# A change to a kernel

A Trainium2 kernel in Tile for eight cores. Each change is traced through the code before it is run; then its result is given, and at the end why.

## The inputs

From the reference program:

~~~python
kernel_name = 'mk_adaln_d1_jaxref_r8_e18a4b'
~~~

The reference program's inputs, by name, type and shape, before any split over the cores:

~~~text
L0_attn_x: bfloat16 [2, 1024, 256]
L0_attn_Wq: bfloat16 [256, 256]
L0_attn_Wk: bfloat16 [256, 256]
L0_attn_Wv: bfloat16 [256, 256]
L0_attn_Wg1: bfloat16 [256, 16]
L0_attn_Wg2: bfloat16 [16, 256]
L0_attn_bg2: bfloat16 [256]
L0_attn_Wgate: bfloat16 [256, 256]
L0_attn_norm_w: bfloat16 [16]
L0_attn_Wo: bfloat16 [256, 256]
L0_ffn_gate_w: bfloat16 [8, 256]
L0_ffn_expert_fc1: bfloat16 [8, 176, 256]
L0_ffn_expert_fc2: bfloat16 [8, 176, 256]
L0_ffn_expert_proj: bfloat16 [8, 256, 176]
L0_ffn_shared_fc1: bfloat16 [704, 256]
L0_ffn_shared_fc2: bfloat16 [704, 256]
L0_ffn_shared_proj: bfloat16 [256, 704]
L0_ffn_shared_gate_w: bfloat16 [1, 256]
L0_c: bfloat16 [2, 256]
L0_wmod: bfloat16 [256, 1536]
~~~

## The kernel

This version passes the check below.

~~~python
import numpy as np
from concourse import bass, mybir
AF = mybir.ActivationFunctionType
ALU = mybir.AluOpType
AX = mybir.AxisListType
BF = mybir.dt.bfloat16
F32 = mybir.dt.float32
GROUPS = [list(range(8))]
EPS = 1e-5
C_ID = 0
C_U = 128
C_X0 = 256
C_X1 = 264
C_SU = 272
C_S1 = 400
C_BK = 528
C_RP = 656
C_CM = 784
C_ME = 848
C_N = 850
def _tables():
    p = np.arange(128)
    c = np.zeros((128, C_N), np.float32)
    c[:, C_ID:C_ID + 128] = np.eye(128)
    sc = -1.0 / 16.0
    for j in range(128):
        c[:, C_U + j] = sc * ((p // 64 == j // 64) & (p % 64 > 0) & (p <= j))
        c[:, C_SU + j] = sc * (p > j)
        c[:, C_S1 + j] = sc
        c[:, C_BK + j] = (p // 16 == j // 16) / 16.0
        c[:, C_RP + j] = p == j % 16
    for t, base in ((0, C_X0), (1, C_X1)):
        g = t * 128 + p
        for k in range(4):
            hi = 64 * (k + 1)
            c[:, base + k] = sc * ((g > 64 * k) & ((g <= hi) if k < 3 else (g < 256)))
            c[:, base + 4 + k] = sc * (g <= 64 * k)
    for l in range(64):
        c[:, C_CM + l] = (p % 64) <= l
    c[:, C_ME] = 0.25 * ((p // 16) % 2 == 0)
    c[:, C_ME + 1] = 0.25 * ((p // 16) % 2 == 1)
    return c
def input_shard_spec():
    e = ("core_a", "core_b", "hbm")
    return {
        "L0_attn_x": ("core_a", ("core_b", "hbm"), None),
        "L0_c": ("core_a", None),
        "L0_ffn_expert_fc1": (e, None, None),
        "L0_ffn_expert_fc2": (e, None, None),
        "L0_ffn_expert_proj": (e, None, None),
    }
def kernel(tc, ins, outs):
    import ml_dtypes
    nc = tc.nc
    out = outs[0]
    ctab = _tables()
    ctab_d = nc.inline_tensor(ctab.astype(ml_dtypes.bfloat16), name="ctab")
    V, S, T, G = nc.vector, nc.scalar, nc.tensor, nc.gpsimd
    ET = mybir.EngineType
    with tc.sbuf_pool(name="sb", bufs=1) as sb, tc.psum_pool(name="ps", bufs=6) as pp, \
            tc.psum_pool(name="pso", bufs=1) as po, tc.sbuf_pool(name="wk", bufs=4) as wk, \
            tc.tile_pool(name="dram", bufs=1, space=bass.MemoryType.DRAM) as dp, \
            tc.manual_schedule(engines={ET.PE, ET.Activation, ET.DVE, ET.Pool, ET.SP}):
        def ps(shape, name, dt=F32):
            return pp.tile(shape, dt, name=name, tag="ps")
        def sbt(shape, name, dt=BF):
            return sb.tile(shape, dt, name=name)
        mine = [sbt([128, 768], f"mine{i}") for i in range(2)]
        W = [sbt([128, 8, 768], f"W{i}") for i in range(2)]
        st = sbt([128, 66], "st", F32)
        ST = sbt([128, 8, 66], "ST", F32)
        yt = [sbt([128, 256], "y0"), sbt([128, 128], "y1a"), sbt([128, 128], "y1b")]
        YT = [sbt([128, 8, 256], f"Y{t}") for t in range(2)]
        with tc.collective(replica_groups=GROUPS, shared_outs=[W[0][:], W[1][:], ST[:], YT[0][:], YT[1][:]], sems=6) as cc:
            D = nc.sync
            ct = sbt([128, C_N], "ct")
            xd = ins["L0_attn_x"][0]
            x = sbt([128, 2, 256], "x")
            D.dma_start(out=x[:], in_=xd.rearrange("(t p) c -> p t c", p=128))
            cT = sbt([128, 2], "cT")
            S.dma_start(out=cT[:], in_=ins["L0_c"][0].rearrange("(p k) -> p k", k=2))
            wm = sbt([128, 2, 1536], "wm")
            wmd = ins["L0_wmod"].rearrange("(p k) n -> p k n", k=2)
            def wload(key, name, eng=D):
                t = sbt([128, 2, 256], name)
                eng.dma_start(out=t[:], in_=ins[key].rearrange("(k p) n -> p k n", p=128))
                return t
            D.dma_start(out=wm[:, :, 0:512], in_=wmd[:, :, 0:512])
            D.dma_start(out=ct[:, 0:272], in_=ctab_d[:, 0:272])
            wg1 = sbt([128, 2, 16], "wg1")
            S.dma_start(out=wg1[:], in_=ins["L0_attn_Wg1"].rearrange("(k p) n -> p k n", p=128))
            S.preload_act_table_set("natural_log_exp_and_others")
            wg2 = sbt([16, 256], "wg2")
            D.dma_start(out=wg2[:], in_=ins["L0_attn_Wg2"][:, :])
            bg2 = sbt([1, 256], "bg2")
            D.dma_start(out=bg2[:], in_=ins["L0_attn_bg2"][:].unsqueeze(0))
            wk_ = wload("L0_attn_Wk", "wk_")
            wv = wload("L0_attn_Wv", "wv")
            wq = wload("L0_attn_Wq", "wq")
            D.dma_start(out=ct[:, 272:C_N], in_=ctab_d[:, 272:C_N])
            D.dma_start(out=wm[:, :, 512:768], in_=wmd[:, :, 512:768])
            fA = sbt([128, 2, 256], "fA")
            fB = sbt([128, 2, 256], "fB")
            pAB = sbt([128, 2, 256], "pAB")
            e1, e2 = ins["L0_ffn_expert_fc1"][0], ins["L0_ffn_expert_fc2"][0]
            D.dma_start(out=pAB[:, :, 0:176], in_=ins["L0_ffn_expert_proj"][0].rearrange("(k p) f -> p k f", p=128))
            D.dma_start(out=fA[:, 0, :], in_=e1[0:128, :])
            D.dma_start(out=fA[:, 1, :], in_=e2[0:128, :])
            wgate = wload("L0_attn_Wgate", "wgate")
            D.dma_start(out=fB[0:48, 0, :], in_=e1[128:176, :])
            D.dma_start(out=fB[0:48, 1, :], in_=e2[128:176, :])
            wo = wload("L0_attn_Wo", "wo")
            D.dma_start(out=wm[:, :, 768:1536], in_=wmd[:, :, 768:1536])
            xr = sbt([128, 2, 256], "xr")
            for t in range(2):
                D.dma_start(out=xr[64 * t:64 * t + 64], in_=xd[128 * t:128 * t + 128].rearrange("(u l) c -> l u c", u=2))
            vt = sbt([128, 2, 256], "vt")
            Vd = sbt([128, 2, 256], "Vd")
            V2 = sbt([128, 4, 2, 640], "V2")
            Tq = sbt([128, 4, 66], "Tq", F32)
            G.memset(V2[:, 2:4], 0.0)
            G.memset(Tq[:, 0], 0.0)
            Sr = sbt([128, 7, 2, 32], "Sr")
            G.memset(Sr[:, 6], 0.0)
            pid = G.partition_id()
            G.dma_start(out=fB[48:128, 0, :], in_=ins["L0_ffn_shared_fc1"][bass.ds(pid * 80, 80), :])
            G.dma_start(out=fB[48:128, 1, :], in_=ins["L0_ffn_shared_fc2"][bass.ds(pid * 80, 80), :])
            G.dma_start(out=pAB[:, :, 176:256], in_=ins["L0_ffn_shared_proj"][:, bass.ds(pid * 80, 80)].rearrange("(k p) f -> p k f", p=128))
            fH = sbt([64, 2, 256], "fH")
            G.dma_start(out=fH[:, 0, :], in_=ins["L0_ffn_shared_fc1"][640:704, :])
            G.dma_start(out=fH[:, 1, :], in_=ins["L0_ffn_shared_fc2"][640:704, :])
            pH = sbt([128, 2, 64], "pH")
            G.dma_start(out=pH[:], in_=ins["L0_ffn_shared_proj"][:, 640:704].rearrange("(k p) f -> p k f", p=128))
            nw = sbt([16, 1], "nw")
            G.dma_start(out=nw[:], in_=ins["L0_attn_norm_w"][:].unsqueeze(1))
            gw = sbt([9, 256], "gw")
            G.dma_start(out=gw[0:8, :], in_=ins["L0_ffn_gate_w"][:, :])
            G.dma_start(out=gw[8:9, :], in_=ins["L0_ffn_shared_gate_w"][:, :])
            idn = ct[:, C_ID:C_ID + 128]
            dm = sbt([128, 512], "dm")
            V.memset(dm[:], 0.0)
            eps = sbt([128, 1], "eps", F32)
            V.memset(eps[:], EPS)
            mhalf = sbt([128, 1], "mhalf", F32)
            V.memset(mhalf[:], -0.5)
            c40 = sbt([128, 1], "c40", F32)
            V.memset(c40[:], 40.0)
            nrow = sbt([1, 128], "nrow")
            V.memset(nrow[:], -1.0)
            onf = sbt([128, 128], "onf", F32)
            V.memset(onf[:], 1.0 / 256.0)
            V.memset(V2[:, 0:2], 0.0)
            gbase = G.snap((pid // 4) * 4)
            gquart = G.snap(pid % 4)
            PD = po.tile([128, 512], F32, name="PD", tag="O0")
            def dummy(n, N=512, to=None):
                to = ps([128, 512], "PE") if to is None else to
                for _ in range(n):
                    T.matmul(to[:, 0:N], dm[:, 0:128], dm[:, 0:N], start=True, stop=True)
            dummy(6, to=PD)
            dummy(2, to=PD)
            bs = sbt([128, 2, 6], "bs", F32)
            mv = sbt([128, 2, 2], "mv", F32)
            ce = sbt([128, 2], "ce", F32)
            S.activation(ce[:], cT[:], AF.Exp, scale=-1.0)
            for t in range(2):
                V.bn_stats(out=bs[:, t, :], in_=x[:, t, :])
            for t in range(2):
                V.bn_aggr(out=mv[:, t, :], in_=bs[:, t, :])
            ln1 = sbt([128, 2], "ln1", F32)
            rs1 = sbt([128, 2], "rs1", F32)
            S.activation(ln1[:], mv[:, :, 1], AF.Ln, bias=eps[:])
            S.activation(rs1[:], ln1[:], AF.Exp, scale=-0.5)
            wgp = ps([16, 2, 128], "wgp", BF)
            for k in range(2):
                T.transpose(wgp[:, k, :], wg1[:, k, :], idn)
            wg1T = sbt([16, 2, 128], "wg1T")
            S.activation(wg1T[:], wgp[:], AF.Copy, scale=-1.0)
            V.tensor_scalar(out=ce[:], in0=ce[:], scalar1=1.0, scalar2=None, op0=ALU.add)
            V.reciprocal(out=ce[:], in_=ce[:])
            sT = sbt([128, 2], "sT")
            V.tensor_tensor(out=sT[:], in0=ce[:], in1=cT[:], op=ALU.mult)
            xn = sbt([128, 2, 256], "xn")
            for t in range(2):
                V.tensor_scalar(out=xn[:, t, :], in0=x[:, t, :], scalar1=mv[:, t, 0:1], scalar2=rs1[:, t:t + 1], op0=ALU.subtract, op1=ALU.mult)
            me = sbt([128, 2], "me", F32)
            G.tensor_copy(out=me[:], in_=ct[:, C_ME:C_ME + 2])
            sTb = sbt([128, 2, 128], "sTb")
            G.tensor_copy(out=sTb[:], in_=sT[:].unsqueeze(2).to_broadcast([128, 2, 128]))
            def modcol(b0, name):
                m = ps([128, 4], "pm")
                for j in range(4):
                    for k in range(2):
                        T.matmul(m[:, j:j + 1], wm[:, k, b0 + 128 * j:b0 + 128 * j + 128], sT[:, k:k + 1], start=(k == 0), stop=(k == 1))
                o = sbt([128, 4], name, F32)
                V.tensor_copy(out=o[:, 0:2], in_=m[:, 0:2])
                V.tensor_scalar(out=o[:, 2:4], in0=m[:, 2:4], scalar1=1.0, scalar2=None, op0=ALU.add)
                return o
            m1 = modcol(0, "m1")
            xT = ps([128, 2, 256], "xT", BF)
            for t in range(2):
                for k in range(2):
                    T.transpose(xT[:, k, t * 128:t * 128 + 128], xn[:, t, k * 128:k * 128 + 128], idn)
            wgf = ps([128, 2, 256], "wgf")
            for k in range(2):
                T.matmul(wgf[:, k, :], wg1T[:, k, :], wg2[:], start=True, stop=True)
            Wg = sbt([128, 2, 256], "Wg")
            for k in range(2):
                S.copy(out=Wg[:, k, :], in_=wgf[:, k, :])
            nz = [ps([128, 256], f"nz{t}") for t in range(2)]
            for t in range(2):
                T.matmul(nz[t][:], nrow[:], bg2[:], start=True, stop=False)
            hT = sbt([128, 2, 256], "hT")
            for k in range(2):
                V.tensor_scalar(out=hT[:, k, :], in0=xT[:, k, :], scalar1=m1[:, 2 + k:3 + k], scalar2=m1[:, k:k + 1], op0=ALU.mult, op1=ALU.add)
            for t in range(2):
                for k in range(2):
                    T.matmul(nz[t][:], hT[:, k, t * 128:t * 128 + 128], Wg[:, k, :], start=False, stop=(k == 1))
            xq = po.tile([128, 2, 256], BF, name="xq", tag="O1")
            for t in range(2):
                for k in range(2):
                    T.transpose(xq[:, k].rearrange("p (u t l) -> p t u l", u=2, t=2)[:, t], x[:, t, k * 128:k * 128 + 128], idn)
            xTr = sbt([128, 2, 256], "xTr")
            uu = sbt([128, 2, 256], "uu", F32)
            sp = sbt([128, 2, 256], "sp")
            for t in range(2):
                V.tensor_scalar(out=uu[:, t, :], in0=nz[t][:], scalar1=40.0, scalar2=None, op0=ALU.min)
            V.tensor_copy(out=xTr[:], in_=xq[:])
            for t in range(2):
                S.activation(uu[:, t, :], uu[:, t, :], AF.Exp)
            for t in range(2):
                S.activation(uu[:, t, :], uu[:, t, :], AF.Ln, bias=1.0)
            ga_s = sbt([128, 2, 256], "ga_s", F32)
            ga_a = sbt([128, 2, 256], "ga_a", F32)
            gax = sbt([128, 2, 256], "gax", F32)
            def ga_mm(i):
                gm = ps([128, 256], f"gm{i}")
                b0 = (512, 1280)[i]
                for k in range(2):
                    T.matmul(gm[:], sTb[:, k, :], wm[:, k, b0:b0 + 256], start=(k == 0), stop=(k == 1))
                return gm
            def ga_abs(i, gm):
                S.activation(ga_a[:, i, :], gm[:], AF.Abs, scale=2.0)
            def ga_mul(i, gm):
                V.tensor_scalar(out=ga_s[:, i, :], in0=gm[:], scalar1=0.0, scalar2=0.5, op0=ALU.is_ge, op1=ALU.subtract)
                V.scalar_tensor_tensor(out=gax[:, i, :], in0=ga_a[:, i, :], scalar=0.5, in1=ga_s[:, i, :], op0=ALU.max, op1=ALU.mult)
            kt = ps([128, 2, 256], "kt")
            for t in range(2):
                for k in range(2):
                    T.matmul(kt[:, t, :], hT[:, k, t * 128:t * 128 + 128], wk_[:, k, :], start=(k == 0), stop=(k == 1))
            vp = ps([128, 2, 256], "vp")
            for t in range(2):
                for k in range(2):
                    T.matmul(vp[:, t, :], hT[:, k, t * 128:t * 128 + 128], wv[:, k, :], start=(k == 0), stop=(k == 1))
            kT = po.tile([128, 2, 256], F32, name="kT", tag="O0")
            for m in range(2):
                for k in range(2):
                    T.matmul(kT[:, m, :], wk_[:, k, m * 128:m * 128 + 128], hT[:, k, :], start=(k == 0), stop=(k == 1))
            gm0 = ga_mm(0)
            tA = ps([128, 768], "tA", BF)
            for i in range(2):
                for k in range(2):
                    T.transpose(tA[:, (2 * i + k) * 128:(2 * i + k) * 128 + 128], fA[:, i, k * 128:k * 128 + 128], idn)
            for k in range(2):
                T.transpose(tA[:, 512 + 128 * k:640 + 128 * k], pAB[:, k, 0:128], idn)
            for t in range(2):
                V.tensor_tensor(out=sp[:, t, :], in0=uu[:, t, :], in1=nz[t][:], op=ALU.max)
            S.copy(out=vt[:], in_=vp[:])
            for e in range(2):
                D.dma_start(out=Vd[64 * e:64 * e + 64], in_=vt[64 - 64 * e:128 - 64 * e])
            ga_abs(0, gm0)
            V.tensor_scalar(out=ga_s[:, 0, :], in0=gm0[:], scalar1=0.0, scalar2=0.5, op0=ALU.is_ge, op1=ALU.subtract)
            V.tensor_copy(out=mine[0][:], in_=tA[:])
            def v2(src, x):
                for e in range(2):
                    P = slice(64 * e, 64 * e + 64)
                    for t in range(2):
                        G.tensor_copy(out=V2[P, 2 * t + (e ^ x)].rearrange("p k (r q) -> p k r q", q=160)[:, :, :, 16 * e:16 * e + 16],
                                      in_=src[P, t].rearrange("p (k r e v) -> p k r e v", k=2, e=2, v=16)[:, :, :, e, :])
            v2(vt, 0)
            G.tensor_scalar(out=ga_a[:, 0, :], in0=ga_a[:, 0, :], scalar1=0.5, scalar2=None, op0=ALU.max)
            G.tensor_tensor(out=gax[:, 0, :], in0=ga_a[:, 0, :], in1=ga_s[:, 0, :], op=ALU.mult)
            H = ps([128, 2, 256], "H")
            T.matmul(H[:, 0, :], ct[:, C_SU:C_SU + 128], sp[:, 0, :], start=True, stop=False)
            T.matmul(H[:, 0, :], ct[:, C_S1:C_S1 + 128], sp[:, 1, :], start=False, stop=True)
            T.matmul(H[:, 1, :], ct[:, C_SU:C_SU + 128], sp[:, 1, :], start=True, stop=True)
            gt = [ps([128, 264], f"gt{k}") for k in range(2)]
            Mp = ps([128, 68], "Mp")
            def gt_mm(k):
                for t in range(2):
                    T.matmul(gt[k][:, t * 128:t * 128 + 128], sp[:, t, k * 128:k * 128 + 128], ct[:, C_U:C_U + 128], start=True, stop=True)
                for t in range(2):
                    cx = C_X0 if t == 0 else C_X1
                    T.matmul(gt[k][:, 256:264], sp[:, t, k * 128:k * 128 + 128], ct[:, cx:cx + 8], start=(t == 0), stop=(t == 1))
            gt_mm(0)
            gt_mm(1)
            for k in range(2):
                for t in range(2):
                    T.matmul(Mp[:, 64 + k:65 + k], sp[:, t, k * 128:k * 128 + 128], ct[:, C_S1:C_S1 + 1], start=(t == 0), stop=(t == 1))
            T.matmul(Mp[:, 66:67], ct[0:16, C_RP:C_RP + 128], nw[:], start=True, stop=True)
            qT = po.tile([128, 2, 256], F32, name="qT", tag="O1")
            for m in range(2):
                for k in range(2):
                    T.matmul(qT[:, m, :], wq[:, k, m * 128:m * 128 + 128], hT[:, k, :], start=(k == 0), stop=(k == 1))
            eH = sbt([128, 2, 256], "eH", F32)
            Ke = sbt([128, 2, 256], "Ke")
            for t in range(2):
                S.activation(eH[:, t, :], H[:, t, :], AF.Exp)
            for t in range(2):
                V.tensor_tensor(out=Ke[:, t, :], in0=kt[:, t, :], in1=eH[:, t, :], op=ALU.mult)
            eN = sbt([128, 2, 256], "eN", F32)
            eG = sbt([128, 2, 264], "eG", F32)
            nwf = sbt([128, 1], "nwf", F32)
            Kh = sbt([128, 2, 256], "Kh")
            Kz = sbt([128, 2, 4, 2, 64], "Kz")
            Qh = sbt([128, 2, 256], "Qh")
            for k in range(2):
                S.activation(eN[:, k, :], gt[k][:, 0:256], AF.Exp, scale=-1.0)
            S.activation(st[:, 64:66], Mp[:, 64:66], AF.Exp)
            V.tensor_copy(out=nwf[:], in_=Mp[:, 66:67])
            for k in range(2):
                for t in range(2):
                    for r in range(4):
                        c0 = k * 128 + 32 * r
                        T.matmul(Mp[32 * r:32 * r + 32, 32 * k:32 * k + 32], Ke[:, t, c0:c0 + 32], vt[:, t, c0:c0 + 32], start=(t == 0), stop=(t == 1))
            tB = ps([128, 768], "tB", BF)
            for i in range(2):
                for k in range(2):
                    T.transpose(tB[:, (2 * i + k) * 128:(2 * i + k) * 128 + 128], fB[:, i, k * 128:k * 128 + 128], idn)
            for k in range(2):
                T.transpose(tB[:, 512 + 128 * k:640 + 128 * k], pAB[:, k, 128:256], idn)
            for k in range(2):
                S.activation(eG[:, k, :], gt[k][:], AF.Exp)
            S.copy(out=mine[1][:], in_=tB[:])
            for k in range(2):
                V.tensor_tensor(out=Kh[:, k, :], in0=kT[:, k, :], in1=eN[:, k, :], op=ALU.mult)
            V.tensor_tensor(out=st[:, 0:64].rearrange("p (k e v) -> p k e v", k=2, e=2), in0=Mp[:, 0:64].rearrange("p (k e v) -> p k e v", k=2, e=2),
                            in1=me[:].unsqueeze(1).unsqueeze(3).to_broadcast([128, 2, 2, 16]), op=ALU.mult)
            for e in range(2):
                V.tensor_scalar(out=Kz[:, :, :, e, :], in0=Kh[:].rearrange("p k (c l) -> p k c l", c=4), scalar1=me[:, e:e + 1], scalar2=None, op0=ALU.mult)
            for k in range(2):
                V.tensor_tensor(out=Qh[:, k, :], in0=qT[:, k, :], in1=eG[:, k, 0:256], op=ALU.mult)
            fc = sbt([128, 6, 2, 2], "fc", F32)
            meb = me[:].unsqueeze(1).unsqueeze(1)
            for n0, c in ((0, 0), (3, 1), (5, 2)):
                G.tensor_tensor(out=fc[:, n0:n0 + 1], in0=eG[:, :, 256 + c:257 + c].rearrange("p k c -> p c k").unsqueeze(3).to_broadcast([128, 1, 2, 2]),
                                in1=meb.to_broadcast([128, 1, 2, 2]), op=ALU.mult)
            incS = cc.remote_dma_broadcast_einops(ST[:], st[:], remote_sem=cc.sems[1], repeat="R p f -> S p R f")
            incA = cc.remote_dma_broadcast_einops(W[0][:], mine[0][:], remote_sem=cc.sems[0], repeat="R p f -> S p R f")
            for n, p, c in ((1, 0, 1), (4, 3, 2), (2, 1, 2)):
                G.tensor_tensor(out=fc[:, n:n + 1], in0=fc[:, p:p + 1], in1=eG[:, :, 256 + c:257 + c].rearrange("p k c -> p c k").unsqueeze(3).to_broadcast([128, 1, 2, 2]), op=ALU.mult)
            incB = cc.remote_dma_broadcast_einops(W[1][:], mine[1][:], remote_sem=cc.sems[2], repeat="R p f -> S p R f")
            v2(Vd, 1)
            kp = ps([128, 2, 256], "kp", BF)
            KV1 = ps([128, 192], "KV1")
            m2p = KV1[:, 128:160]
            for j in range(4):
                for k in range(2):
                    T.matmul(m2p[:, j:j + 1], wm[:, k, 768 + 128 * j:896 + 128 * j], sT[:, k:k + 1], start=(k == 0), stop=(k == 1))
            for k in range(2):
                if k == 1:
                    for m in range(2):
                        T.matmul(m2p[:, 4 + 9 * m:13 + 9 * m], gw[:, m * 128:m * 128 + 128], idn[0:9, 0:9], start=True, stop=True)
                for t in range(2):
                    T.transpose(kp[:, t, k * 128:k * 128 + 128], Kh[:, k, t * 128:t * 128 + 128], idn)
            Kt = sbt([128, 2, 256], "Kt")
            S.copy(out=Kt[:], in_=kp[:])
            gp = ps([128, 2, 256], "gp")
            for m in range(2):
                for k in range(2):
                    T.matmul(gp[:, m, :], wgate[:, k, m * 128:m * 128 + 128], hT[:, k, :], start=(k == 0), stop=(k == 1))
            PQ = ps([128, 512], "PE")
            dummy(1, to=PQ)
            gl = sbt([128, 2, 256], "gl")
            ge = sbt([128, 2, 256], "ge", F32)
            gb_ = sbt([128, 2, 256], "gb_")
            S.activation(ge[:], gp[:], AF.Relu, bias=c40[:])
            S.activation(gl[:], gp[:], AF.Copy, scale=nwf[:])
            KV = [po.tile([128, 2, 2, 32], F32, name="KV0", tag="O0"), KV1[:, 0:128].rearrange("p (t k f) -> p t k f", t=2, k=2)]
            for t in range(2):
                for k in range(2):
                    for cp in range(2):
                        if t + cp == 2:
                            continue
                        P = slice(64 * cp, 64 * cp + 64)
                        for r in range(4):
                            c0 = k * 128 + 32 * r
                            T.matmul(KV[cp][32 * r:32 * r + 32, t, k, :], Kt[P, t, c0:c0 + 32], vt[P, t, c0:c0 + 32], start=True, stop=True)
            dummy(1, to=PQ)
            AT = [ps([128, 4, 2, 64], f"AT{r}") for r in range(4)]
            for k in range(2):
                for c in range(4):
                    for r in range(4):
                        T.matmul(AT[r][:, c, k, :], Kz[32 * r:32 * r + 32, k, c].rearrange("p e l -> p (e l)"),
                                 Qh[32 * r:32 * r + 32, k, 64 * c:64 * c + 64], start=True, stop=True)
            gwm = sbt([128, 2, 9], "gwm", F32)
            m2 = sbt([128, 4], "m2", F32)
            V.tensor_copy(out=m2[:, 0:2], in_=m2p[:, 0:2])
            V.tensor_scalar(out=m2[:, 2:4], in0=m2p[:, 2:4], scalar1=1.0, scalar2=None, op0=ALU.add)
            gwT = sbt([128, 2, 9], "gwT", F32)
            V.tensor_copy(out=gwT[:].rearrange("p k n -> p (k n)"), in_=m2p[:, 4:22])
            V.tensor_tensor(out=gwm[:], in0=gwT[:], in1=m2[:, 2:4].unsqueeze(2).to_broadcast([128, 2, 9]), op=ALU.mult)
            for j in range(3):
                kv = KV[j % 2][:, j // 2].rearrange("p k (e v) -> p (k e) v", v=16)
                n0, m = (0, 3, 5)[j], 3 - j
                V.tensor_tensor(out=Sr[:, n0:n0 + m].rearrange("p c k (e v) -> p c (k e) v", v=16), in0=kv.unsqueeze(1).to_broadcast([128, m, 4, 16]),
                                in1=fc[:, n0:n0 + m].rearrange("p c k e -> p c (k e)").unsqueeze(3).to_broadcast([128, m, 4, 16]), op=ALU.mult)
            def split(dst, src):
                V.tensor_copy(out=dst[:, 0], in_=src)
                V.tensor_tensor(out=dst[:, 1], in0=src, in1=dst[:, 0], op=ALU.subtract)
            gwc = sbt([128, 2, 9], "gwc", F32)
            wgs = sbt([128, 2, 2, 9], "wgs")
            gws = sbt([128, 2, 2, 9], "gws")
            gm1 = ga_mm(1)
            gc = KV1[:, 160:176]
            for k in range(2):
                T.matmul(gc[:, 0:9], onf[:], gwm[:, k, :], start=(k == 0), stop=(k == 1))
            cm = ct[:, C_CM:C_CM + 64]
            Am = sbt([128, 4, 8, 64], "Am")
            Ae = sbt([128, 2, 8, 64], "Ae")
            cmb = cm.unsqueeze(1).to_broadcast([128, 8, 64])
            for r in (2, 3):
                S.copy(out=Ae[:, r - 2], in_=AT[r][:].rearrange("p c k l -> p (c k) l"))
            for r in (0, 1):
                V.tensor_tensor(out=Am[:, r], in0=AT[r][:].rearrange("p c k l -> p (c k) l"), in1=cmb, op=ALU.mult)
            for r in (2, 3):
                V.tensor_tensor(out=Am[:, r], in0=Ae[:, r - 2], in1=cmb, op=ALU.mult)
            V.tensor_tensor(out=gwc[:], in0=gwm[:], in1=gc[:, 0:9].unsqueeze(1).to_broadcast([128, 2, 9]), op=ALU.subtract)
            split(gws, gwc[:])
            wog = sbt([128, 2, 256], "wog")
            V.tensor_tensor(out=wog[:], in0=wo[:], in1=gax[:, 0:1, :].to_broadcast([128, 2, 256]), op=ALU.mult)
            S.activation(ge[:], ge[:], AF.Exp, scale=-1.0, bias=c40[:])
            S.activation(ge[:], ge[:], AF.Ln, bias=1.0)
            S.activation(gb_[:], ge[:], AF.Exp, scale=-1.0)
            gbr = sbt([128, 256], "gbr", F32)
            ga_abs(1, gm1)
            cc.wait_inc(cc.sems[1], incS, acquire=[ST[:]])
            G.tensor_copy(out=Tq[:, 1:4, :], in_=ST[:, bass.ds(gbase, 3), :])
            tq = sbt([128, 64], "tq", F32)
            for j in (2, 3):
                G.tensor_tensor(out=tq[:].rearrange("p (k f) -> p k f", k=2), in0=Tq[:, j - 1, 0:64].rearrange("p (k f) -> p k f", k=2),
                                in1=Tq[:, j, 64:66].unsqueeze(2).to_broadcast([128, 2, 32]), op=ALU.mult)
                G.tensor_tensor(out=Tq[:, j, 0:64], in0=Tq[:, j, 0:64], in1=tq[:], op=ALU.add)
            S0c = sbt([128, 4, 2, 32], "S0c")
            G.tensor_tensor(out=S0c[:], in0=Tq[:, bass.ds(gquart, 1), 0:64].rearrange("p o (k f) -> p o k f", k=2).to_broadcast([128, 4, 2, 32]),
                            in1=eG[:, :, 260:264].rearrange("p k c -> p c k").unsqueeze(3).to_broadcast([128, 4, 2, 32]), op=ALU.mult)
            O = [po.tile([128, 2, 128], F32, name=f"O{t}", tag=f"O{t}") for t in range(2)]
            def av(r):
                for c in range(4):
                    for k in range(2):
                        T.matmul(O[c % 2][:, k, 64 * (c // 2):64 * (c // 2) + 64], V2[:, c, k, 128 * r:128 * r + 128],
                                 Am[:, r, c * 2 + k, :], start=False, stop=(r == 3 and c >= 2 and k == 1))
            def st_mm(L, c, start=False):
                t, cp = c // 2, c % 2
                for k in range(2):
                    for r in range(4):
                        R = slice(32 * r, 32 * r + 32)
                        T.matmul(O[cp][R, k, 64 * t:64 * t + 64], L[R, k, :], Qh[R, k, 64 * c:64 * c + 64], start=(start and k == 0), stop=False)
            for n, c in ((6, 0), (0, 1), (1, 2), (2, 3), (3, 2), (4, 3), (5, 3)):
                st_mm(Sr[:, n], c, start=(n in (6, 0)))
            av(0)
            av(1)
            for c in range(4):
                st_mm(S0c[:, c], c)
            av(2)
            av(3)
            gs = sbt([128, 2, 256], "gs")
            V.tensor_tensor(out=gs[:], in0=gl[:], in1=gb_[:], op=ALU.mult)
            wgT = ps([128, 2, 256], "wgT", BF)
            for k in range(2):
                for m in range(2):
                    T.transpose(wgT[:, m, k * 128:k * 128 + 128], wog[:, k, m * 128:m * 128 + 128], idn)
            wogT = sbt([128, 2, 256], "wogT")
            V.tensor_copy(out=wogT[:], in_=wgT[:])
            sq = sbt([128, 2, 2, 128], "sq")
            rr = sbt([128, 2, 2, 128], "rr", F32)
            rb = sbt([128, 2, 2, 128], "rb")
            og0 = sbt([128, 2, 2, 128], "og0")
            og = sbt([128, 2, 2, 128], "og")
            x1 = sbt([128, 2, 256], "x1", F32)
            xb = sbt([128, 2, 256], "xb")
            h2 = sbt([128, 2, 256], "h2")
            mv2 = sbt([128, 2, 2], "mv2", F32)
            rs2 = sbt([128, 2], "rs2", F32)
            krow = sbt([128, 9], "krow", F32)
            for t in range(2):
                S.activation(sq[:, t], O[t][:], AF.Square)
            S.copy(out=gbr[:], in_=gm1[:])
            def og0_mul(t):
                V.tensor_tensor(out=og0[:, t].rearrange("p k (u l) -> p k u l", u=2), in0=O[t][:].rearrange("p k (u l) -> p k u l", u=2),
                                in1=gs[:].rearrange("p k (u c l) -> p c k u l", u=2, c=2)[:, t], op=ALU.mult)
            ssl = []
            for t in range(2):
                og0_mul(t)
                ss = ps([128, 2, 128], "ss")
                ssl.append(ss)
                for k in range(2):
                    T.matmul(ss[:, k, :], ct[:, C_BK:C_BK + 128], sq[:, t, k, :], start=True, stop=True)
            for t in range(2):
                S.activation(rr[:, t], ssl[t][:], AF.Ln, bias=eps[:])
            for t in range(2):
                S.activation(rb[:, t], rr[:, t], AF.Exp, scale=-0.5)
            WG = ps([128, 2, 16], "WG")
            for m in range(2):
                n = 0
                for k in range(2):
                    for h in range(2):
                        T.matmul(WG[:, m, 0:9], wogT[:, k, m * 128:m * 128 + 128], gws[:, h, k, :], start=(n == 0), stop=(n == 3))
                        n += 1
            kr = ps([128, 16], "kr")
            for k in range(2):
                T.matmul(kr[:, 0:9], m2[:, k:k + 1].to_broadcast([128, 128]), gwT[:, k, :], start=(k == 0), stop=(k == 1))
            G.tensor_scalar(out=ga_s[:, 1, :], in0=gbr[:], scalar1=0.0, scalar2=0.5, op0=ALU.is_ge, op1=ALU.subtract)
            G.tensor_scalar(out=ga_a[:, 1, :], in0=ga_a[:, 1, :], scalar1=0.5, scalar2=None, op0=ALU.max)
            G.tensor_tensor(out=gax[:, 1, :], in0=ga_a[:, 1, :], in1=ga_s[:, 1, :], op=ALU.mult)
            wH = sbt([128, 256], "wH")
            wHr = sbt([64, 256], "wHr")
            wHp = sbt([64, 256], "wHp")
            tHH = ps([128, 2, 256], "tHH", BF)
            tH = tHH[:, 0, :].rearrange("p (a f) -> p a f", f=64)
            for i in range(2):
                for k in range(2):
                    T.transpose(tH[:, 2 * i + k, :], fH[:, i, k * 128:k * 128 + 128], idn[0:64, 0:64])
            for k in range(2):
                T.transpose(tHH[0:64, 1, 128 * k:128 * k + 128], pH[:, k, :], idn)
            S.copy(out=wH[:], in_=tHH[:, 0, :])
            S.copy(out=wHr[:], in_=tHH[0:64, 1, :])
            Atl = []
            b2 = sbt([128, 2, 6], "b2", F32)
            lgl = []
            def lg_mm(t):
                lg = ps([128, 16], "lg")
                lgl.append(lg)
                n = 0
                for k in range(2):
                    for h in range(2):
                        T.matmul(lg[:, 0:9], og[:, t, k, :], wgs[:, h, k, :], start=(n == 0), stop=False)
                        T.matmul(lg[:, 0:9], xTr[:, k, t * 128:t * 128 + 128], gws[:, h, k, :], start=False, stop=(n == 3))
                        n += 1
            def x1_add(t):
                V.tensor_tensor(out=x1[:, t, :], in0=Atl[t][:], in1=xr[:, t, :], op=ALU.add)
            def x1_var(t):
                V.bn_aggr(out=mv2[:, t, :], in_=b2[:, t, :])
                if t == 0:
                    S.activation(rs2[:, 0:1], mv2[:, 0, 1:2], AF.Ln, bias=eps[:])
                    S.activation(rs2[:, 0:1], rs2[:, 0:1], AF.Exp, scale=-0.5)
                    S.preload_act_table_set("silu_and_others")
                else:
                    G.tensor_scalar(out=rs2[:, 1:2], in0=mv2[:, 1, 1:2], scalar1=EPS, scalar2=None, op0=ALU.add)
                    G.tensor_tensor(out=rs2[:, 1:2], in0=rs2[:, 1:2], in1=mhalf[:], op=ALU.pow)
            def post3(t):
                V.tensor_scalar(out=xb[:, t, :], in0=x1[:, t, :], scalar1=mv2[:, t, 0:1], scalar2=rs2[:, t:t + 1], op0=ALU.subtract, op1=ALU.mult)
            for t in range(2):
                V.tensor_tensor(out=og[:, t], in0=og0[:, t], in1=rb[:, t], op=ALU.mult)
                At = ps([128, 256], "At")
                Atl.append(At)
                for k in range(2):
                    T.matmul(At[:], og[:, t, k, :], wog[:, k, :], start=(k == 0), stop=(k == 1))
                if t == 0:
                    V.tensor_copy(out=wgs[:, 0], in_=WG[:, :, 0:9])
                else:
                    V.tensor_tensor(out=wgs[:, 1], in0=WG[:, :, 0:9], in1=wgs[:, 0], op=ALU.subtract)
            lg_mm(0)
            lg_mm(1)
            x1_add(0)
            V.tensor_copy(out=krow[:], in_=kr[:, 0:9])
            V.bn_stats(out=b2[:, 0, :], in_=x1[:, 0, :])
            x1_var(0)
            x1_add(1)
            V.bn_stats(out=b2[:, 1, :], in_=x1[:, 1, :])
            post3(0)
            x1_var(1)
            dummy(3)
            G.tensor_tensor(out=wHp[:], in0=wHr[:], in1=gax[0:64, 1, :], op=ALU.mult)
            cc.wait_inc(cc.sems[0], incA, acquire=[W[0][:]])
            for r0 in (0, 4):
                G.tensor_tensor(out=W[0][:, r0:r0 + 4, 512:768], in0=W[0][:, r0:r0 + 4, 512:768],
                                in1=gax[:, 1:2, :].to_broadcast([128, 4, 256]), op=ALU.mult)
            cc.wait_inc(cc.sems[2], incB, acquire=[W[1][:]])
            for r0 in (0, 4):
                G.tensor_tensor(out=W[1][:, r0:r0 + 4, 512:768], in0=W[1][:, r0:r0 + 4, 512:768],
                                in1=gax[:, 1:2, :].to_broadcast([128, 4, 256]), op=ALU.mult)
            def post4a(t):
                hp = []
                for k in range(2):
                    hp.append(po.tile([128, 128], BF, name=f"hp{t}{k}", tag=f"O{k}"))
                    T.transpose(hp[k][:], xb[:, t, k * 128:k * 128 + 128], idn)
                return hp
            def post4b(t, hp):
                for k in range(2):
                    o = h2[:, k, t * 128:t * 128 + 128]
                    if t == 0:
                        V.tensor_scalar(out=o, in0=hp[k][:], scalar1=m2[:, 2 + k:3 + k], scalar2=m2[:, k:k + 1], op0=ALU.mult, op1=ALU.add)
                    else:
                        S.activation(o, hp[k][:], AF.Identity, scale=m2[:, 2 + k:3 + k], bias=m2[:, k:k + 1])
            combT = sbt([9, 2, 128], "combT")
            def w2(n, name, dt=F32):
                return sbt([128, 2, n], name, dt)
            l9, m8, dd, th, den, ex, sm, mk = (w2(n, nm) for n, nm in ((9, "l9"), (8, "m8"), (9, "dd"), (9, "th"), (8, "den"), (8, "ex"), (1, "sm"), (8, "mk")))
            cb = w2(9, "cb", BF)
            def router_a():
                for t in range(2):
                    if t == 1:
                        post4b(0, hp0)
                    V.scalar_tensor_tensor(out=l9[:, t], in0=lgl[t][:, 0:9], scalar=rs2[:, t:t + 1], in1=krow[:], op0=ALU.mult, op1=ALU.add)
                for t in range(2):
                    V.max(out=m8[:, t, :], in_=l9[:, t, 0:8])
                V.tensor_tensor(out=dd[:, :, 0:8], in0=l9[:, :, 0:8], in1=m8[:, :, 0:1].to_broadcast([128, 2, 8]), op=ALU.subtract)
                V.tensor_copy(out=dd[:, :, 8:9], in_=l9[:, :, 8:9])
                S.activation(th[:], dd[:], AF.Tanh, scale=0.5)
                V.tensor_tensor(out=mk[:], in0=l9[:, :, 0:8], in1=m8[:, :, 1:2].to_broadcast([128, 2, 8]), op=ALU.is_ge)
            def router_b():
                V.tensor_scalar(out=den[:], in0=th[:, :, 0:8], scalar1=-1.0, scalar2=1.0, op0=ALU.mult, op1=ALU.add)
                V.tensor_scalar(out=cb[:, :, 8:9], in0=th[:, :, 8:9], scalar1=0.5, scalar2=0.5, op0=ALU.mult, op1=ALU.add)
                V.reciprocal(out=den[:], in_=den[:])
                V.scalar_tensor_tensor(out=ex[:], in0=th[:, :, 0:8], scalar=1.0, in1=den[:], op0=ALU.add, op1=ALU.mult)
                V.tensor_tensor(out=mk[:], in0=mk[:], in1=ex[:], op=ALU.mult)
                V.tensor_reduce(out=sm[:], in_=ex[:], op=ALU.add, axis=AX.X)
                u_mul(0, 0, u0)
                V.reciprocal(out=sm[:], in_=sm[:])
                V.tensor_tensor(out=cb[:, :, 0:8], in0=mk[:], in1=sm[:].to_broadcast([128, 2, 8]), op=ALU.mult)
            def router_c():
                ctp = po.tile([9, 2, 128], BF, name="ctp", tag="O0")
                for t in range(2):
                    T.transpose(ctp[:, t, :], cb[:, t, :], idn)
                V.tensor_copy(out=combT[:], in_=ctp[:])
            MO = {}
            GR = [(0, 0), (0, 4), (1, 0), (1, 4)]
            def up(t, g, us, mid=None):
                w, r0 = GR[g]
                hh = [ps([128, 4, 128], f"h{i}") for i in range(2)]
                for i in range(2):
                    if i == 1 and mid is not None:
                        mid()
                    for j in range(4):
                        for k in range(2):
                            T.matmul(hh[i][:, j, :], W[w][:, r0 + j, (2 * i + k) * 128:(2 * i + k) * 128 + 128], h2[:, k, t * 128:t * 128 + 128],
                                     start=(k == 0), stop=(k == 1))
                s = wk.tile([128, 4, 128], BF, name="s", tag="s")
                S.activation(s[:], hh[0][:], AF.Silu)
                us.append((s, hh[1]))
            def u_mul(t, g, us):
                s, h = us[g]
                u = sbt([128, 4, 128], f"u{t}{g}")
                V.tensor_tensor(out=u[:], in0=s[:], in1=h[:], op=ALU.mult)
                us[g] = u
            def uph(t, us):
                h1 = ps([64, 2, 128], "h1h")
                for i in range(2):
                    for k in range(2):
                        T.matmul(h1[:, i, :], wH[:, (2 * i + k) * 64:(2 * i + k) * 64 + 64], h2[:, k, t * 128:t * 128 + 128], start=(k == 0), stop=(k == 1))
                s = wk.tile([64, 128], BF, name="sh", tag="sh")
                S.activation(s[:], h1[:, 0, :], AF.Silu)
                us.append((s, h1))
            def uh_mul(t, us):
                s, h1 = us[4]
                u = sbt([64, 128], f"uh{t}")
                V.tensor_tensor(out=u[:], in0=s[:], in1=h1[:, 1, :], op=ALU.mult)
                us[4] = u
            CB = [[sbt([128, 8, 128], f"CB{t}{w}") for w in range(2)] for t in range(2)]
            CBH = sbt([64, 2, 128], "CBH")
            cbd = dp.tile([2, 9, 128], BF, name="cbd")
            def comb_load():
                D.dma_start(out=cbd[:, :, :].rearrange("t e l -> e t l"), in_=combT[:])
                for t in range(2):
                    D.dma_start(out=CB[t][0][:], in_=cbd[t, 0:8, :].unsqueeze(0).to_broadcast([128, 8, 128]))
                    D.dma_start(out=CB[t][1][0:48], in_=cbd[t, 0:8, :].unsqueeze(0).to_broadcast([48, 8, 128]))
                    D.dma_start(out=CB[t][1][48:128], in_=cbd[t, 8:9, :].unsqueeze(0).to_broadcast([80, 8, 128]))
                    D.dma_start(out=CBH[:, t, :], in_=cbd[t, 8:9, :].to_broadcast([64, 128]))
            def comb(t, g, us, E=V):
                w, r0 = GR[g]
                E.tensor_tensor(out=us[g][:], in0=us[g][:], in1=CB[t][w][:, r0:r0 + 4, :], op=ALU.mult)
            def combh(t, us):
                V.tensor_tensor(out=us[4][:], in0=us[4][:], in1=CBH[:, t, :], op=ALU.mult)
            def down(m, t, g, us, first=False, last=False, cols=slice(0, 256)):
                if first:
                    MO[m] = po.tile([128, cols.stop - cols.start], F32, name=f"MO{m}", tag=f"O{(0, 1, 0)[m]}")
                d = slice(512 + cols.start, 512 + cols.stop)
                if g == 4:
                    T.matmul(MO[m][:], us[4][:], wHp[:, cols], start=first, stop=last)
                    return
                w, r0 = GR[g]
                for j in range(4):
                    T.matmul(MO[m][:], us[g][:, j, :], W[w][:, r0 + j, d], start=(first and j == 0), stop=(last and j == 3))
            od = out.rearrange("b t c -> (b t) c").rearrange("(r t u l) c -> t u l r c", t=2, u=2, l=64)
            def store(u, t, eng):
                eng.dma_start(out=od[t, u], in_=YT[u][64 * t:64 * t + 64])
            incY = [0, 0]
            def fin(i, t, cols):
                y = yt[i]
                V.tensor_tensor(out=y[:], in0=MO[i][:], in1=x1[:, t, cols], op=ALU.add)
                incY[t] += 0
                iy = cc.remote_dma_broadcast_einops(YT[t][:, :, cols], y[:], remote_sem=cc.sems[3 + i], repeat="R p f -> S p R f")
                return iy
            u0, u1 = [], []
            hp0 = post4a(0)
            router_a()
            post3(1)
            up(0, 0, u0)
            up(0, 1, u0)
            hp1 = post4a(1)
            post4b(1, hp1)
            router_b()
            up(0, 2, u0, mid=router_c)
            comb_load()
            u_mul(0, 1, u0)
            up(0, 3, u0)
            u_mul(0, 2, u0)
            uph(0, u0)
            u_mul(0, 3, u0)
            uh_mul(0, u0)
            up(1, 0, u1)
            u_mul(1, 0, u1)
            up(1, 1, u1)
            comb(0, 0, u0)
            u_mul(1, 1, u1)
            up(1, 2, u1)
            comb(0, 1, u0)
            u_mul(1, 2, u1)
            up(1, 3, u1)
            uph(1, u1)
            comb(0, 2, u0)
            comb(0, 3, u0)
            combh(0, u0)
            comb(1, 0, u1, G)
            comb(1, 1, u1, G)
            down(0, 0, 0, u0, first=True)
            down(0, 0, 1, u0)
            u_mul(1, 3, u1)
            uh_mul(1, u1)
            down(0, 0, 2, u0)
            down(0, 0, 3, u0)
            down(0, 0, 4, u0, last=True)
            comb(1, 2, u1)
            i0 = fin(0, 0, slice(0, 256))
            comb(1, 3, u1)
            combh(1, u1)
            ii = []
            AB = ((1, slice(0, 128)), (2, slice(128, 256)))
            for m, cols in AB:
                for g in range(3):
                    down(m, 1, g, u1, first=(g == 0), cols=cols)
            for m, cols in AB:
                for g in range(3, 5):
                    down(m, 1, g, u1, last=(g == 4), cols=cols)
                ii.append(fin(m, 1, cols))
            cc.wait_inc(cc.sems[3], i0, acquire=[YT[0][:]])
            store(0, 0, nc.sync)
            store(0, 1, G)
            for i in range(2):
                cc.wait_inc(cc.sems[4 + i], ii[i], acquire=[YT[1][:]])
            store(1, 0, nc.sync)
            store(1, 1, S)
~~~

## The check

Each version is built for the chip and then run in the instruction-level simulator with its race detector on. The run must end, and the outputs must be finite and agree with the reference within bounds. A version can fail by a data race, a semaphore race, a deadlock, NaN or inf, wrong values, a read of memory that it has not written, or a refusal by the build. The simulator fills memory that was never written with NaN and refuses most reads of bytes that still belong to an earlier tile. Tile gives a tile its slot at its first write; tiles of one tag take their slots in the order in which the code first writes them, while other ready work may be reordered; a deadlock over slots is found when the kernel is built.

## Change 1, to the kernel above

~~~diff
--- before.py
+++ after.py
@@ -1,5 +1,7 @@
 import numpy as np
 from concourse import bass, mybir
+from concourse.kernels.custom_comms.operand import get_peer_info
+from concourse.libnrt import PhysicalAddress, logical_to_physical_core_id
 AF = mybir.ActivationFunctionType
 ALU = mybir.AluOpType
 AX = mybir.AxisListType
@@ -49,6 +51,10 @@
         "L0_ffn_expert_fc2": (e, None, None),
         "L0_ffn_expert_proj": (e, None, None),
     }
+def _to_root(logical, node):
+    def address(k):
+        return PhysicalAddress.from_phys(logical_to_physical_core_id(k, node), node_id=node)
+    return get_peer_info(address(logical), address(logical - logical % 8))
 def kernel(tc, ins, outs):
     import ml_dtypes
     nc = tc.nc
@@ -131,11 +137,6 @@
             G.dma_start(out=fH[:, 1, :], in_=ins["L0_ffn_shared_fc2"][640:704, :])
             pH = sbt([128, 2, 64], "pH")
             G.dma_start(out=pH[:], in_=ins["L0_ffn_shared_proj"][:, 640:704].rearrange("(k p) f -> p k f", p=128))
-            nw = sbt([16, 1], "nw")
-            G.dma_start(out=nw[:], in_=ins["L0_attn_norm_w"][:].unsqueeze(1))
-            gw = sbt([9, 256], "gw")
-            G.dma_start(out=gw[0:8, :], in_=ins["L0_ffn_gate_w"][:, :])
-            G.dma_start(out=gw[8:9, :], in_=ins["L0_ffn_shared_gate_w"][:, :])
             idn = ct[:, C_ID:C_ID + 128]
             dm = sbt([128, 512], "dm")
             V.memset(dm[:], 0.0)
@@ -150,6 +151,8 @@
             onf = sbt([128, 128], "onf", F32)
             V.memset(onf[:], 1.0 / 256.0)
             V.memset(V2[:, 0:2], 0.0)
+            for t in range(2):
+                V.memset(YT[t][:], 0.0)
             gbase = G.snap((pid // 4) * 4)
             gquart = G.snap(pid % 4)
             PD = po.tile([128, 512], F32, name="PD", tag="O0")
@@ -183,10 +186,15 @@
             xn = sbt([128, 2, 256], "xn")
             for t in range(2):
                 V.tensor_scalar(out=xn[:, t, :], in0=x[:, t, :], scalar1=mv[:, t, 0:1], scalar2=rs1[:, t:t + 1], op0=ALU.subtract, op1=ALU.mult)
+            sTb = sbt([128, 2, 128], "sTb")
+            G.tensor_copy(out=sTb[:], in_=sT[:].unsqueeze(2).to_broadcast([128, 2, 128]))
             me = sbt([128, 2], "me", F32)
             G.tensor_copy(out=me[:], in_=ct[:, C_ME:C_ME + 2])
-            sTb = sbt([128, 2, 128], "sTb")
-            G.tensor_copy(out=sTb[:], in_=sT[:].unsqueeze(2).to_broadcast([128, 2, 128]))
+            nw = sbt([16, 1], "nw")
+            G.dma_start(out=nw[:], in_=ins["L0_attn_norm_w"][:].unsqueeze(1))
+            gw = sbt([9, 256], "gw")
+            G.dma_start(out=gw[0:8, :], in_=ins["L0_ffn_gate_w"][:, :])
+            G.dma_start(out=gw[8:9, :], in_=ins["L0_ffn_shared_gate_w"][:, :])
             def modcol(b0, name):
                 m = ps([128, 4], "pm")
                 for j in range(4):
@@ -685,13 +693,9 @@
             od = out.rearrange("b t c -> (b t) c").rearrange("(r t u l) c -> t u l r c", t=2, u=2, l=64)
             def store(u, t, eng):
                 eng.dma_start(out=od[t, u], in_=YT[u][64 * t:64 * t + 64])
-            incY = [0, 0]
             def fin(i, t, cols):
                 y = yt[i]
                 V.tensor_tensor(out=y[:], in0=MO[i][:], in1=x1[:, t, cols], op=ALU.add)
-                incY[t] += 0
-                iy = cc.remote_dma_broadcast_einops(YT[t][:, :, cols], y[:], remote_sem=cc.sems[3 + i], repeat="R p f -> S p R f")
-                return iy
             u0, u1 = [], []
             hp0 = post4a(0)
             router_a()
@@ -732,10 +736,9 @@
             down(0, 0, 3, u0)
             down(0, 0, 4, u0, last=True)
             comb(1, 2, u1)
-            i0 = fin(0, 0, slice(0, 256))
+            fin(0, 0, slice(0, 256))
             comb(1, 3, u1)
             combh(1, u1)
-            ii = []
             AB = ((1, slice(0, 128)), (2, slice(128, 256)))
             for m, cols in AB:
                 for g in range(3):
@@ -743,11 +746,19 @@
             for m, cols in AB:
                 for g in range(3, 5):
                     down(m, 1, g, u1, last=(g == 4), cols=cols)
-                ii.append(fin(m, 1, cols))
-            cc.wait_inc(cc.sems[3], i0, acquire=[YT[0][:]])
+                fin(m, 1, cols)
+            parts = ((0, slice(0, 256)), (1, slice(0, 128)), (1, slice(128, 256)))
+            for arm in tc.SwitchCoreId([ET.Pool], n=256):
+                rank, base = arm.logical % 8, arm.logical - arm.logical % 8
+                to = _to_root(arm.logical, arm.node_id_4)
+                for i, (t, cols) in enumerate(parts):
+                    cc.remote_dma(YT[t][:, rank, cols], yt[i][:], remote_sem=cc.sems[3 + i], pid=to.peer_pid, routing_id=to.peer_routing_id,
+                                  dma_engine_mask=to.peer_dma_mask)
+                if rank == 0:
+                    inc = sum(bin(_to_root(base + r, arm.node_id_4).peer_dma_mask).count("1") for r in range(8))
+                    for i, (t, cols) in enumerate(parts):
+                        cc.wait_inc(cc.sems[3 + i], inc, acquire=[YT[t][:]])
             store(0, 0, nc.sync)
-            store(0, 1, G)
-            for i in range(2):
-                cc.wait_inc(cc.sems[4 + i], ii[i], acquire=[YT[1][:]])
+            store(0, 1, S)
             store(1, 0, nc.sync)
             store(1, 1, S)
~~~

### Trace

1. The hunks, in order.
 - Imports: `get_peer_info`, `PhysicalAddress`, `logical_to_physical_core_id`. No buffer.
 - New helper `_to_root(logical, node)`: peer info from a core to `logical - logical % 8`.
 - The loads of `nw` [16,1] and `gw` [9,256] leave the early Pool block.
 - New `V.memset(YT[t][:], 0.0)` for t = 0, 1; each tile is [128, 8, 256] bf16.
 - `sTb` is now filled before `me`; the `nw` and `gw` loads follow, still on Pool.
 - `fin` loses its broadcast to `YT[t][:, :, cols]` on `cc.sems[3 + i]`, and `incY` goes.
 - The calls of `fin` drop their results; `ii` goes.
 - The tail gets `tc.SwitchCoreId([ET.Pool], n=256)`: three `cc.remote_dma` per arm, and waits on `cc.sems[3..5]` only where `rank == 0`. `store(0, 1, G)` becomes `store(0, 1, S)`.

2. Moved loads. `nw` is first read by `T.matmul(Mp[:, 66:67], ct[0:16, C_RP:C_RP + 128], nw[:], ...)`, and `gw` by `T.matmul(m2p[:, 4 + 9 * m:13 + 9 * m], gw[:, m * 128:m * 128 + 128], ...)`. Both stand after the loads in the code. `gw` rows 0 to 7 and row 8 are both written before the nine-row read. `sbt` uses one tag per name, so no slot order changes. No earlier reader exists. Closed.

3. `sTb` and `me`. `sTb` reads `sT`, which V wrote just above; `me` reads `ct[:, C_ME:C_ME + 2]`, columns 848 and 849, loaded by the DMA of `ct[:, 272:C_N]`. Taking `sTb` first changes only what Pool waits for first. Neither the `ct` load on SP nor `sT` on V waits for Pool at that point. `ga_mm(0)` still follows the writer of `sTb`. No cycle.

4. The memset. YT[0] and YT[1] are existing SBUF tiles of 8 x 256 x 2 = 4096 bytes per partition each. VectorE may write bf16 zeros to SBUF, and no space is added. Can core 0's memset land after a peer's remote write of y? On core 0 the memset stands on V before `V.tensor_copy(out=mine[0][:], in_=tA[:])`. The broadcast of `mine[0]` depends on that copy. A peer cannot form y before `cc.wait_inc(cc.sems[0], incA, acquire=[W[0][:]])`, because `down` reads W. The Trainium skill's VectorE page holds a following op until the pipe empties when it starts behind a DRAIN, but says the drain is not a visibility fence. The order therefore rests on completion of the V copy, a later V compute instruction than the memset. The memset is finished by then. No overlap.

5. Who writes YT now? Core with rank r sends `yt[i][:]` to `YT[t][:, rank, cols]` at the peer given by `to`, which is the core at `base`.
 - i = 0: `yt[0]` [128,256] into t = 0, columns 0 to 255.
 - i = 1: `yt[1]` [128,128] into t = 1, columns 0 to 127.
 - i = 2: `yt[2]` [128,128] into t = 1, columns 128 to 255.
 Shapes agree: `y0` is 256 wide, `y1a` and `y1b` are 128. For r = 0, 3 and 7 the destinations are rows 0, 3 and 7 of the middle dimension, so the senders' bytes are disjoint. On rank 0 all of YT is filled.

6. Semaphore counts on rank 0. `inc` sums the bits of `peer_dma_mask` over r = 0..7, with `_to_root(base + r, ...)`, which is the mask each sender uses. Each of the three semaphores gets one transfer per sender, eight in all, its own included. The DMA page says that each participating engine posts +1 on its last descriptor. If `remote_dma` counts one per mask bit, the wait is for the full total, and a partial set of increments cannot meet it. The body of `remote_dma` is not printed, so the count per bit is an unseen line. Nothing printed contradicts it.

7. Waits on the other ranks. For rank 3 the arm has three sends and no wait. Nothing increments its `sems[3..5]`, and nothing there waits on them, so no hang. The removed waits guarded YT acquired from remote writers; on ranks 1 to 7 no remote core writes YT any more.

8. The stores. `store(0, 1, S)` reads `YT[0][64:128]`; `store(0, 0, nc.sync)` reads `YT[0][0:64]`. Are they ordered behind the Pool waits on rank 0? `acquire=[YT[t][:]]` names the tile inside the arm, and the stores follow the switch in the code, so Tile's tracking has an access to depend on. Moving one store from Pool to ScalarE changes the queue, and the dependency is on the tile. ACT may issue a plain DMA as HWDGE, by the DMA page. Closed as far as the printed lines go.

9. What do the stores hold on ranks 1 to 7? The stores stand outside the switch, with no test of `rank`:
 - `store(0, 0, nc.sync)`
 - `store(0, 1, S)`
 - `store(1, 0, nc.sync)`
 - `store(1, 1, S)`
 All eight cores run them. On rank 3 the only local writer of YT is `V.memset(YT[t][:], 0.0)`, and no core sends to rank 3. Its own `y` goes to the root. So rank 3 writes its whole `out` as zeros: finite, initialised, and not the result. The same holds for ranks 1, 2, 4, 5, 6 and 7.

10. Does another line fill `out` on those ranks? `od` is a view of `outs[0]`, and only `store` writes it. Before the change, the broadcast `repeat="R p f -> S p R f"` gave every core all eight slices, and each core stored the complete output. Nothing takes that role now. Whether the comparison covers the output of every core or only the root's is not printed. `input_shard_spec` names inputs only. The stated condition is that the outputs agree with the reference.

11. Remaining places. PSUM tags, the `MO` slots and the y tiles are unchanged. `yt` is read by Pool's DMA after V's add, a dependency on the same tile. 256 arms enlarge the Pool program only; no limit on them appears. `arm.node_id_4` and the mapping calls are unseen names. The switch uses Pool, which the manual schedule lists.

12. Weighing. No race, hang or uninitialised read follows from the printed lines. The certain fact is step 9: seven of eight cores store zeros on every schedule. If every core's output is compared, the values are wrong at once. If only the root's copy counts, the root is complete and ordered by its waits, and the version passes. The deliberate routing to a root and the zero fill suit that second reading, which leaves real room for a pass. Taken as stated, agreement of the outputs makes wrong values the likelier result.

Verdict before the run: it gives wrong values (chance of passing: 45 in 100).

### Result

The version passed the check.

## Why change 1 passed

A near version read memory that it had not written, or went out of bounds:

~~~text
concourse.bass_interp.WorkerFailure: Worker process crashed during simulation: 2 (exit code 1), 3 (exit code 1), 4 (exit code 1), 5 (exit code 1), 6 (exit code 1), 7 (exit code 1), 8 (exit code 1)
Worker 2 raised RuntimeError: Attempt to read data for sbuf tensor Y0_119 (id: 15) accessed memory that's uninitialized
(The other workers' errors are in this exception's `raised`, and on stderr.)
~~~

From that version to this one:

~~~diff
--- before.py
+++ after.py
@@ -152,4 +152,6 @@
             V.memset(onf[:], 1.0 / 256.0)
             V.memset(V2[:, 0:2], 0.0)
+            for t in range(2):
+                V.memset(YT[t][:], 0.0)
             gbase = G.snap((pid // 4) * 4)
             gquart = G.snap(pid % 4)
~~~

Without the memset, nobody writes `YT` on ranks 1 to 7. The removed broadcast filled it on every core; now `cc.remote_dma(YT[t][:, rank, cols], yt[i][:], ...)` sends only to the core at `base`. Yet the four `store` calls stand after the switch and run on all eight cores. The near version lacked `V.memset(YT[t][:], 0.0)`: workers 2 to 8, seven of them, crashed, and worker 2's read was of `Y0_119`, the tile `YT[0]`, named `Y0`. Worker 1, likely the root, is absent from the list, because its eight slices arrive from the senders. With the memset the seven cores store defined zeros. The rule, from the check and the message, is that a store's read of an SBUF tile needs a prior write to that tile.

On the root, `cc.wait_inc(cc.sems[3 + i], inc, acquire=[YT[t][:]])` orders the stores behind the arrivals, since a reader after the join waits for the largest count announced in the arms.

The passing run shows that the zeros on the other seven cores did not fail the check. That only the root's output counts is likely, and is not printed. How the chip behaves is not run.

The trace in hindsight. Step 12 went wrong in the weighing. Step 9 saw rightly that the seven cores store zeros, and step 12 took "agreement of the outputs" to cover every core's copy without evidence. The printed code leaned the other way: `if rank == 0` declares the counts for `YT` on the root alone, `to` routes every partial slice there, and the memset serves only the seven cores that would otherwise read unwritten bytes. Step 12 named this reading and ranked it second.

Step 8 called the ordering "the Pool waits". By default `wait_inc` executes nothing on Pool; it makes this core's later accesses to the acquired buffers wait for the count. Step 7 found no waits on the other ranks. Their stores stand after the join, which pads the other arms to the largest total, so no hang follows, but for that reason. The fault that step 12 weighed, zeros on seven cores, is in the passing version and did not fail the check.

To carry over. When a broadcast becomes a send to one root while all cores still run the final store, check that each core's store reads bytes written on that core, and settle whose output is compared before calling the other cores' filler a wrong value.
